# Parity of the gated-FFN elementwise stage in a software-pipelined pre-LN attention plus FP4 FFN kernel

A Trainium2 kernel in raw Bass, reviewed for correctness before it was run.

## The reference

~~~python
import numpy as np
import jax
import jax.numpy as jnp
def _softmax(x, axis=-1):
    return jax.nn.softmax(x, axis=axis)
def _gelu(x):
    return jax.nn.gelu(x, approximate=True)
def _silu(x):
    return jax.nn.silu(x)
def _sigmoid(x):
    return jax.nn.sigmoid(x)
def _layernorm(x, axis=-1, eps=1e-05):
    m = jnp.mean(x, axis=axis, keepdims=True)
    v = jnp.var(x, axis=axis, keepdims=True)
    return (x - m) / jnp.sqrt(v + eps)
def _scatter_add(tgt, idx, src, axis=0):
    return tgt.at[idx].add(src)
def _segment_sum(src, seg, n):
    return jax.ops.segment_sum(src, seg, n)
kernel_name = 'mk_seq_preln_d1_jaxref_r8_96ab4f'
def setup_inputs(seed: int=0):
    np.random.seed(seed)
    _w = jnp.asarray
    def _L0_attn_setup():
        import jax, jax.numpy as jnp
        import numpy as np
        BASE_THETA = 0.5
        K_DOP = 0.2
        K_NOR = 0.15
        K_SERO = 0.1
        DIM = 128
        key = jax.random.key(seed)
        ks = jax.random.split(key, 9)
        scale = 1.0 / np.sqrt(DIM)
        x = jax.random.normal(ks[0], (2, 256, DIM), dtype=jnp.float32)
        Wq = jax.random.normal(ks[1], (DIM, DIM), dtype=jnp.float32) * scale
        bq = jnp.zeros((DIM,), dtype=jnp.float32)
        Wk = jax.random.normal(ks[2], (DIM, DIM), dtype=jnp.float32) * scale
        bk = jnp.zeros((DIM,), dtype=jnp.float32)
        Wv = jax.random.normal(ks[3], (DIM, DIM), dtype=jnp.float32) * scale
        bv = jnp.zeros((DIM,), dtype=jnp.float32)
        Wo = jax.random.normal(ks[4], (DIM, DIM), dtype=jnp.float32) * scale
        bo = jnp.zeros((DIM,), dtype=jnp.float32)
        return {'x': x, 'Wq': Wq, 'bq': bq, 'Wk': Wk, 'bk': bk, 'Wv': Wv, 'bv': bv, 'Wo': Wo, 'bo': bo}
    _L0_attn_in = _L0_attn_setup()
    def _L0_ffn_setup():
        import jax, jax.numpy as jnp
        import numpy as np
        BLOCK = 16
        _GRID = jnp.array([0.0, 0.5, 1.0, 1.5, 2.0, 3.0, 4.0, 6.0], dtype=jnp.float32)
        _MID = jnp.array([0.25, 0.75, 1.25, 1.75, 2.5, 3.5, 5.0], dtype=jnp.float32)
        def fp4_quant_dequant(x):
            shape = x.shape
            xb = x.reshape(shape[:-1] + (shape[-1] // BLOCK, BLOCK))
            scale = jnp.max(jnp.abs(xb), axis=-1, keepdims=True) / 6.0
            scale = jnp.maximum(scale, jnp.float32(1e-12))
            xn = xb / scale
            idx = jnp.searchsorted(_MID, jnp.abs(xn))
            q = _GRID[idx] * jnp.sign(xn) * scale
            return q.reshape(shape)
        def fp4_linear(x, w):
            xq = fp4_quant_dequant(x)
            wq = fp4_quant_dequant(w)
            return jnp.einsum('bsk,nk->bsn', xq, wq)
        key = jax.random.key(seed)
        k1, k2, k3, k4 = jax.random.split(key, 4)
        H, I = (128, 352)
        x = jax.random.normal(k1, (4, 512, H), dtype=jnp.float32)
        w_gate = jax.random.normal(k2, (I, H), dtype=jnp.float32) * 0.02
        w_up = jax.random.normal(k3, (I, H), dtype=jnp.float32) * 0.02
        w_down = jax.random.normal(k4, (H, I), dtype=jnp.float32) * 0.02
        return {'x': x, 'w_gate': w_gate, 'w_up': w_up, 'w_down': w_down}
    _L0_ffn_in = _L0_ffn_setup()
    _d = {'L0_attn_x': _L0_attn_in['x'], 'L0_attn_Wq': _L0_attn_in['Wq'], 'L0_attn_bq': _L0_attn_in['bq'], 'L0_attn_Wk': _L0_attn_in['Wk'], 'L0_attn_bk': _L0_attn_in['bk'], 'L0_attn_Wv': _L0_attn_in['Wv'], 'L0_attn_bv': _L0_attn_in['bv'], 'L0_attn_Wo': _L0_attn_in['Wo'], 'L0_attn_bo': _L0_attn_in['bo'], 'L0_ffn_w_gate': _L0_ffn_in['w_gate'], 'L0_ffn_w_up': _L0_ffn_in['w_up'], 'L0_ffn_w_down': _L0_ffn_in['w_down']}
    _x0 = _d['L0_attn_x']
    _d['L0_attn_x'] = jax.random.normal(jax.random.fold_in(jax.random.key(seed), 1), (1, 2048, 128), dtype=_x0.dtype)
    del _x0
    return _d
def reference(L0_attn_x, L0_attn_Wq, L0_attn_bq, L0_attn_Wk, L0_attn_bk, L0_attn_Wv, L0_attn_bv, L0_attn_Wo, L0_attn_bo, L0_ffn_w_gate, L0_ffn_w_up, L0_ffn_w_down):
    def _L0_attn_ref(x, Wq, bq, Wk, bk, Wv, bv, Wo, bo):
        import jax, jax.numpy as jnp
        import numpy as np
        BASE_THETA = 0.5
        K_DOP = 0.2
        K_NOR = 0.15
        K_SERO = 0.1
        DIM = 128
        q = jnp.einsum('bsd,ed->bse', x, Wq) + bq
        k = jnp.einsum('bsd,ed->bse', x, Wk) + bk
        v = jnp.einsum('bsd,ed->bse', x, Wv) + bv
        qk = jnp.einsum('bsd,btd->bst', q, k)
        theta = BASE_THETA + K_DOP * jax.nn.sigmoid(qk) + K_NOR * jnp.tanh(qk) + K_SERO * jax.nn.relu(qk)
        attn = jax.nn.softmax(theta, axis=-1)
        out = jnp.einsum('bst,btd->bsd', attn, v)
        return jnp.einsum('bsd,ed->bse', out, Wo) + bo
    def _L0_ffn_ref(x, w_gate, w_up, w_down):
        import jax, jax.numpy as jnp
        import numpy as np
        BLOCK = 16
        _GRID = jnp.array([0.0, 0.5, 1.0, 1.5, 2.0, 3.0, 4.0, 6.0], dtype=jnp.float32)
        _MID = jnp.array([0.25, 0.75, 1.25, 1.75, 2.5, 3.5, 5.0], dtype=jnp.float32)
        def fp4_quant_dequant(x):
            shape = x.shape
            xb = x.reshape(shape[:-1] + (shape[-1] // BLOCK, BLOCK))
            scale = jnp.max(jnp.abs(xb), axis=-1, keepdims=True) / 6.0
            scale = jnp.maximum(scale, jnp.float32(1e-12))
            xn = xb / scale
            idx = jnp.searchsorted(_MID, jnp.abs(xn))
            q = _GRID[idx] * jnp.sign(xn) * scale
            return q.reshape(shape)
        def fp4_linear(x, w):
            xq = fp4_quant_dequant(x)
            wq = fp4_quant_dequant(w)
            return jnp.einsum('bsk,nk->bsn', xq, wq)
        gate = fp4_linear(x, w_gate)
        y = fp4_linear(x, w_up)
        h = jax.nn.silu(gate) * y
        return fp4_linear(h, w_down)
    x = L0_attn_x
    x = x + _L0_attn_ref(_layernorm(x, axis=-1), L0_attn_Wq, L0_attn_bq, L0_attn_Wk, L0_attn_bk, L0_attn_Wv, L0_attn_bv, L0_attn_Wo, L0_attn_bo)
    x = x + _L0_ffn_ref(_layernorm(x, axis=-1), L0_ffn_w_gate, L0_ffn_w_up, L0_ffn_w_down)
    return x
_drawn_inputs = setup_inputs
def setup_inputs(seed=0):
    import zlib
    import numpy as np
    out = dict(_drawn_inputs(seed))
    spreads = {'L0_attn_bq': (0.0, 0.8),
     'L0_attn_bk': (0.0, 0.8),
     'L0_attn_bv': (0.0, 0.1),
     'L0_attn_bo': (0.0, 0.1)}
    factors = {'L0_ffn_w_gate': 5.615, 'L0_ffn_w_up': 5.352, 'L0_ffn_w_down': 5.367}
    for name, (base, spread) in spreads.items():
        noise = np.random.default_rng([zlib.crc32(name.encode()), seed]).standard_normal(out[name].shape)
        drawn = base * np.exp(spread * noise) if base else spread * noise
        out[name] = jnp.asarray(drawn.astype(out[name].dtype))
    for name, factor in factors.items():
        out[name] = (out[name] * factor).astype(out[name].dtype)
    return out
~~~

## The kernel before

This version read memory that it had not written, or went out of bounds:

~~~text
RuntimeError: Attempt to read data for sbuf tensor tg (id: 57) accessed memory that's uninitialized
~~~

~~~python
import concourse.bass as bass
from concourse import mybir
from contextlib import ExitStack
def preln_attention_fp4_ffn_kernel(nc, x, Wq, bq, Wk, bk, Wv, bv, Wo, bo, w_gate, w_up, w_down, out):
    fp32, fp16 = mybir.dt.float32, mybir.dt.float16
    ALU, ACT, AX = mybir.AluOpType, mybir.ActivationFunctionType, mybir.AxisListType
    P = 128
    S, D = x.shape[1], x.shape[2]
    NT = S // P
    INNER = w_gate.shape[0]
    BLOCK = 16
    WROWS = 88
    WT = INNER // WROWS
    QC = D + INNER
    HALF = S // 2
    BANK = 512
    EPS = 1e-5
    LAST = 5
    SHRINK = 1.0 - 2.0 ** -22
    MAGIC = 2.0 ** 22
    FLOOR = 1.25
    x_rows = x[0, :, :].rearrange("(p i) d -> p i d", i=NT)
    out_rows = out[0, :, :].rearrange("(p i) d -> p i d", i=NT)
    ctx = ExitStack()
    with ctx:
        def sb(name, shape, dt=fp32):
            return ctx.enter_context(nc.sbuf_tensor(name, shape, dt))
        def sem(name):
            return ctx.enter_context(nc.semaphore(name))
        x_sb = sb("x_sb", [P, NT, D])
        xbo = sb("xbo", [P, NT, D])
        w_in = sb("w_in", [P, 4, D])
        bias_col = sb("bias_col", [P, 3])
        bo_rows = sb("bo_rows", [P, D])
        ident = sb("ident", [P, P])
        minus_half = sb("minus_half", [P, NT])
        stats1 = sb("stats1", [P, NT, 6])
        mv1 = sb("mv1", [P, NT, 2])
        rstd1 = sb("rstd1", [P, NT])
        xnT_hi = sb("xnT_hi", [P, S], fp16)
        xnT_lo = sb("xnT_lo", [P, S], fp16)
        wT_hi = sb("wT_hi", [P, 3, D], fp16)
        wT_lo = sb("wT_lo", [P, 3, D], fp16)
        woT = sb("woT", [P, D])
        kT_hi = sb("kT_hi", [P, S], fp16)
        kT_lo = sb("kT_lo", [P, S], fp16)
        qT_hi = sb("qT_hi", [P, S], fp16)
        qT_lo = sb("qT_lo", [P, S], fp16)
        vo = sb("vo", [P, NT, D])
        wgu_in = sb("wgu_in", [WROWS, 2 * WT, D])
        wd_in = sb("wd_in", [P, INNER])
        wgu_q = sb("wgu_q", [WROWS, 2 * WT, D])
        wgu_a = sb("wgu_a", [WROWS, 2 * WT, D])
        wd_q = sb("wd_q", [P, INNER])
        wd_a = sb("wd_a", [P, INNER])
        wgu_s = sb("wgu_s", [WROWS, 3, 2 * WT * D // BLOCK])
        wd_s = sb("wd_s", [P, 3, INNER // BLOCK])
        wguT = sb("wguT", [P, 2, INNER])
        wdT = sb("wdT", [P, 3, P])
        th1 = sb("th1", [P, 2, S])
        th2 = sb("th2", [P, 2, S])
        rl = sb("rl", [P, 2, S])
        rmax = sb("rmax", [P, 2, 2])
        nbias = sb("nbias", [P, 2])
        theta = sb("theta", [P, 2, S])
        prob = sb("prob", [P, 2, S])
        den = sb("den", [P, 2])
        rden = sb("rden", [P, 2])
        probT = sb("probT", [P, 2, S])
        xn = probT[:, 0, :].rearrange("p (i d) -> p i d", d=D)
        vT = prob[:, 0, :]
        x2 = sb("x2", [P, D])
        st2 = sb("st2", [P, 6])
        mv2 = sb("mv2", [P, 2])
        ve2 = sb("ve2", [P, 1])
        rs2 = sb("rs2", [P, 1])
        qsrc = sb("qsrc", [P, 2, QC])
        qsc = sb("qsc", [P, 3, QC // BLOCK])
        qv = sb("qv", [P, QC])
        qa = sb("qa", [P, QC])
        qdst = sb("qdst", [P, 2, BANK])
        ffT = sb("ffT", [P, 2, BANK])
        tg = sb("tg", [P, 2, INNER])
        ga = sb("ga", [P, INNER])
        yo = sb("yo", [P, 2, D])
        ps = ctx.enter_context(nc.psum_tensor("ps", [P, 8, BANK], fp32))
        flat = ps[:, :, :].rearrange("p b n -> p (b n)")
        scores = [flat[:, 0:HALF], flat[:, HALF:S]]
        RING = 4
        ps_pv, ps_dn = ps[:, 6, 0:D], ps[:, 7, 0:D]
        ps_gate, ps_up = ps[:, 2, 0:INNER], ps[:, 3, 0:INNER]
        s_xin = [sem(f"s_xin{c}") for c in range(4)]
        s_w = sem("s_w")
        s_bias = sem("s_bias")
        s_bo = sem("s_bo")
        s_wgu = sem("s_wgu")
        s_wd = sem("s_wd")
        s_store = sem("s_store")
        s_zero = sem("s_zero")
        s_ident = sem("s_ident")
        s_ln1 = sem("s_ln1")
        s_rstd1 = sem("s_rstd1")
        s_xn = sem("s_xn")
        s_xbo = sem("s_xbo")
        s_job = sem("s_job")
        s_up_hi = sem("s_up_hi")
        s_up_lo = sem("s_up_lo")
        s_wq = sem("s_wq")
        s_qk = sem("s_qk")
        s_tanh = sem("s_tanh")
        s_relu = sem("s_relu")
        s_nb = sem("s_nb")
        s_u = sem("s_u")
        s_theta = sem("s_theta")
        s_exp = sem("s_exp")
        s_pt = sem("s_pt")
        s_ptc = sem("s_ptc")
        s_pv = sem("s_pv")
        s_x2 = sem("s_x2")
        s_keep = sem("s_keep")
        s_c = sem("s_c")
        s_ve = sem("s_ve")
        s_rs = sem("s_rs")
        s_q = sem("s_q")
        s_abs = sem("s_abs")
        s_wabs = sem("s_wabs")
        s_xhq = sem("s_xhq")
        s_ft = sem("s_ft")
        s_fc = sem("s_fc")
        s_gate = sem("s_gate")
        s_up = sem("s_up")
        s_tg = sem("s_tg")
        s_ga = sem("s_ga")
        s_h = sem("s_h")
        s_dn = sem("s_dn")
        s_y = sem("s_y")
        block = ctx.enter_context(nc.Block())
        def wait(eng, s, v):
            if not (isinstance(v, int) and v <= 0):
                eng.wait_ge(s, v)
        def tile(t, i):
            return t[:, bass.ds(i, 1), :].rearrange("p a n -> p (a n)")
        def quant_cols(live):
            return slice(0 if live(2) else D, QC if live(4) else D)
        def slots(eng, body):
            first, pairs = LAST + 1, (NT - LAST - 1) // 2
            for j in range(first):
                body(j, j % 2, lambda off, j=j: 0 <= j - off < NT)
            with eng.Fori(first, first + 2 * pairs - 1, 2) as j:
                body(j, 0, lambda off: True)
                body(j + 1, 1, lambda off: True)
            for j in range(first + 2 * pairs, NT + LAST):
                body(j, j % 2, lambda off, j=j: 0 <= j - off < NT)
        JOBS = 24
        HAS_LO = [n <= 12 for n in range(JOBS)]
        def lo_done(n):
            return sum(HAS_LO[:n + 1])
        @block.sync
        def _(sp):
            for c in range(4):
                sp.dma_start(x_sb[:, 4 * c:4 * c + 4, :], x_rows[:, 4 * c:4 * c + 4, :]).then_inc(s_xin[c], 16)
            sp.dma_start(bo_rows[:, :], bo.rearrange("(a n) -> a n", a=1).broadcast_to([P, D])).then_inc(s_bo, 16)
            for a, w in enumerate((w_gate, w_up)):
                sp.dma_start(wgu_in[:, WT * a:WT * a + WT, :],
                             w.rearrange("(t p) k -> p t k", p=WROWS)).then_inc(s_wgu, 16)
            sp.dma_start(wd_in[:, :], w_down).then_inc(s_wd, 16)
            def body(j, par, live):
                if live(5):
                    sp.wait_ge(s_y, j - 5 + 1)
                    sp.dma_start(tile(out_rows, j - 5), yo[:, par ^ 1, :]).then_inc(s_store, 16)
            slots(sp, body)
            sp.wait_ge(s_store, 16 * NT)
        @block.gpsimd
        def _(pool):
            nc.gpsimd.memset(ident[:, :], 0.0).then_inc(s_zero, 1)
            pool.wait_ge(s_zero, 1)
            nc.gpsimd.affine_select(out=ident[:, :], in_=ident[:, :], compare_op=ALU.not_equal, fill=1.0,
                                    base=0, pattern=[[-1, P]], channel_multiplier=1).then_inc(s_ident, 1)
            nc.gpsimd.memset(minus_half[:, :], -0.5)
            nc.gpsimd.memset(qdst[:, :, QC:BANK], 0.0).then_inc(s_zero, 1)
            pool.wait_ge(s_zero, 2)
            for c in range(4):
                pool.wait_ge(s_ln1, 9 * (c + 1))
                nc.gpsimd.tensor_tensor(rstd1[:, 4 * c:4 * c + 4], mv1[:, 4 * c:4 * c + 4, 1],
                                        minus_half[:, 0:4], ALU.pow).then_inc(s_rstd1, 1)
            pool.wait_ge(s_bo, 16)
            for i in range(NT):
                if i % 4 == 0:
                    pool.wait_ge(s_xin[i // 4], 16)
                nc.gpsimd.tensor_tensor(xbo[:, i, :], x_sb[:, i, :], bo_rows[:, :], ALU.add).then_inc(s_xbo, 1)
            def body(j, par, live):
                if live(2):
                    pool.wait_ge(s_ve, j - 2 + 1)
                    wait(pool, s_c, 4 * (j - 2))
                    nc.gpsimd.tensor_tensor(rs2[:, :], ve2[:, :], minus_half[:, 0:1], ALU.pow).then_inc(s_rs, 1)
                if live(0):
                    wait(pool, s_exp, j - 1)
                    for h in range(2):
                        pool.wait_ge(s_u, 2 * j + h + 1)
                        cols = slice(h * HALF, (h + 1) * HALF)
                        nc.gpsimd.tensor_tensor(theta[:, par, cols], rl[:, par, cols], th1[:, par, cols],
                                                ALU.add).then_inc(s_theta, 1)
            slots(pool, body)
        @block.scalar
        def _(act):
            for n, w in enumerate((Wk, Wq, Wv, Wo)):
                act.dma_start(w_in[:, n, :], w).then_inc(s_w, 16)
            for n, b in enumerate((bk, bq, bv)):
                act.dma_start(bias_col[:, n:n + 1], b.rearrange("(p a) -> p a", a=1)).then_inc(s_bias, 16)
            for n in range(JOBS):
                if n == 21:
                    act.wait_ge(s_wq, 4)
                    nc.scalar.activation(wgu_a[:, :, :], wgu_q[:, :, :], ACT.Abs, scale=MAGIC).then_inc(s_wabs, 1)
                    act.wait_ge(s_wq, 11)
                    nc.scalar.activation(wd_a[:, :], wd_q[:, :], ACT.Abs, scale=MAGIC).then_inc(s_wabs, 1)
                act.wait_ge(s_job, n + 1)
                bank = ps[:, n % 8, :]
                if n == 0:
                    nc.scalar.copy(wT_hi[:, :, :], bank[:, 0:3 * D].rearrange("p (w n) -> p w n", w=3))
                    ins = nc.scalar.copy(woT[:, :], bank[:, 3 * D:4 * D])
                elif n < 5:
                    ins = nc.scalar.copy(xnT_hi[:, (n - 1) * BANK:n * BANK], bank)
                elif n < 17:
                    kind, g = divmod(n - 5, 4)
                    dst = (kT_hi, qT_hi, vT)[kind]
                    if n == 5:
                        act.wait_ge(s_bias, 48)
                    ins = nc.scalar.activation(dst[:, g * BANK:(g + 1) * BANK], bank, ACT.Identity,
                                               bias=bias_col[:, kind:kind + 1])
                elif n < 21:
                    g = n - 17
                    ins = nc.scalar.copy(vo[:, 4 * g:4 * g + 4, :], bank.rearrange("p (i n) -> p i n", i=4))
                elif n < 23:
                    ins = nc.scalar.copy(wguT[:, n - 21, :], bank[:, 0:INNER])
                else:
                    nc.scalar.copy(wdT[:, 0:2, :], bank[:, 0:2 * P].rearrange("p (t n) -> p t n", t=2))
                    ins = nc.scalar.copy(wdT[0:INNER - 2 * P, 2, :], bank[0:INNER - 2 * P, 2 * P:3 * P])
                ins.then_inc(s_up_hi, 1)
            def tanhs(j, par, h):
                cols = slice(h * HALF, (h + 1) * HALF)
                act.wait_ge(s_qk, 2 * j + h + 1)
                wait(act, s_theta, 2 * (j - 2) + h + 1)
                nc.scalar.activation(th1[:, par, cols], scores[h], ACT.Tanh, scale=0.5)
                nc.scalar.activation(th2[:, par, cols], scores[h], ACT.Tanh).then_inc(s_tanh, 1)
            def evacuate(j, par, g):
                act.wait_ge(s_pt, 4 * (j - 1) + g + 1)
                if g == 0:
                    wait(act, s_pv, j - 2)
                bank = RING + (par + g + (g > 1)) % 2
                nc.scalar.copy(probT[:, par, g * BANK:(g + 1) * BANK], ps[:, bank, :]).then_inc(s_ptc, 1)
            def body(j, par, live):
                if live(1):
                    act.wait_ge(s_theta, 2 * j)
                    act.wait_ge(s_nb, j)
                    wait(act, s_pt, 4 * (j - 2))
                    wait(act, s_x2, j - 2)
                    nc.scalar.activation(prob[:, par ^ 1, :], theta[:, par ^ 1, :], ACT.Exp, scale=0.1,
                                         bias=nbias[:, par ^ 1:(par ^ 1) + 1],
                                         accum_out=den[:, par ^ 1:(par ^ 1) + 1]).then_inc(s_exp, 1)
                if live(0):
                    tanhs(j, par, 0)
                if live(1):
                    evacuate(j, par, 0)
                    evacuate(j, par, 1)
                if live(3) or live(5):
                    act.wait_ge(s_ft, j - 2)
                    bank = ps[:, RING + par, :]
                    lo, hi = (0 if live(3) else D), (BANK if live(5) else D)
                    wait(act, s_up, j - 4 if live(3) else NT)
                    wait(act, s_dn, j - 6)
                    nc.scalar.copy(ffT[:, par, lo:hi], bank[:, lo:hi]).then_inc(s_fc, 1)
                if live(0):
                    tanhs(j, par, 1)
                if live(1):
                    evacuate(j, par, 2)
                if live(2) or live(4):
                    act.wait_ge(s_q, 6 * (j - 2) + 4)
                    cols = quant_cols(live)
                    nc.scalar.activation(qa[:, cols], qv[:, cols], ACT.Abs, scale=MAGIC).then_inc(s_abs, 1)
                if live(1):
                    evacuate(j, par, 3)
                if live(3):
                    act.wait_ge(s_gate, j - 2)
                    wait(act, s_ga, j - 4)
                    nc.scalar.activation(tg[:, par, :], ps_gate, ACT.Tanh, scale=0.5).then_inc(s_tg, 1)
            slots(act, body)
        @block.vector
        def _(dve):
            def over(t, nb):
                return t.rearrange("p (b a) -> p b a", a=1).broadcast_to([t.shape[0], nb, BLOCK])
            def blocks(t):
                return t.rearrange("p (b e) -> p b e", e=BLOCK)
            def quantize(src, sc, v, a, dst, steps, base, magnitudes, count, done):
                amax, scale, inv = sc[:, 0, :], sc[:, 1, :], sc[:, 2, :]
                nb = src.shape[1] // BLOCK
                nc.vector.tensor_reduce(amax, blocks(src), AX.X, ALU.max, apply_absolute_value=True).then_inc(steps, 1)
                yield
                dve.wait_ge(steps, base + 1)
                nc.vector.tensor_scalar(scale, amax, 1.0 / 6.0, 1e-12, ALU.mult, ALU.max).then_inc(steps, 1)
                yield
                dve.wait_ge(steps, base + 2)
                nc.vector.reciprocal(inv, scale).then_inc(steps, 1)
                yield
                dve.wait_ge(steps, base + 3)
                nc.vector.scalar_tensor_tensor(out=blocks(v), in0=blocks(src), scalar=SHRINK, in1=over(inv, nb),
                                               op0=ALU.mult, op1=ALU.mult).then_inc(steps, 1)
                yield
                dve.wait_ge(magnitudes, count)
                nc.vector.scalar_tensor_tensor(out=v, in0=a, scalar=FLOOR * MAGIC, in1=v,
                                               op0=ALU.max, op1=ALU.add).then_inc(steps, 1)
                yield
                dve.wait_ge(steps, base + 5)
                nc.vector.scalar_tensor_tensor(out=v, in0=a, scalar=FLOOR * MAGIC, in1=v,
                                               op0=ALU.max, op1=ALU.subtract).then_inc(steps, 1)
                yield
                dve.wait_ge(steps, base + 6)
                nc.vector.scalar_tensor_tensor(out=blocks(dst), in0=blocks(v), scalar=-1.0, in1=over(scale, nb),
                                               op0=ALU.mult, op1=ALU.mult).then_inc(done, 1)
                yield
            for c in range(4):
                dve.wait_ge(s_xin[c], 16)
                for i in range(4 * c, 4 * c + 4):
                    nc.vector.bn_stats(stats1[:, i, :], x_sb[:, i, :]).then_inc(s_ln1, 1)
                for i in range(4 * c, 4 * c + 4):
                    dve.wait_ge(s_ln1, 9 * c + i % 4 + 1)
                    nc.vector.bn_aggr(mv1[:, i, :], stats1[:, i, :]).then_inc(s_ln1, 1)
                dve.wait_ge(s_ln1, 9 * c + 8)
                nc.vector.tensor_scalar(mv1[:, 4 * c:4 * c + 4, 1], mv1[:, 4 * c:4 * c + 4, 1], EPS, None,
                                        ALU.add).then_inc(s_ln1, 1)
            for i in range(NT):
                dve.wait_ge(s_rstd1, i // 4 + 1)
                nc.vector.tensor_scalar(xn[:, i, :], x_sb[:, i, :], mv1[:, i, 0:1], rstd1[:, i:i + 1],
                                        ALU.subtract, ALU.mult).then_inc(s_xn, 1)
            for n in range(JOBS):
                if not HAS_LO[n]:
                    continue
                dve.wait_ge(s_up_hi, n + 1)
                bank = ps[:, n % 8, :]
                if n == 0:
                    ins = nc.vector.tensor_tensor(wT_lo[:, :, :], bank[:, 0:3 * D].rearrange("p (w n) -> p w n", w=3),
                                                  wT_hi[:, :, :], ALU.subtract)
                elif n < 5:
                    cols = slice((n - 1) * BANK, n * BANK)
                    ins = nc.vector.tensor_tensor(xnT_lo[:, cols], bank, xnT_hi[:, cols], ALU.subtract)
                else:
                    kind, g = divmod(n - 5, 4)
                    hi, lo = ((kT_hi, kT_lo), (qT_hi, qT_lo))[kind]
                    cols = slice(g * BANK, (g + 1) * BANK)
                    ins = nc.vector.scalar_tensor_tensor(out=lo[:, cols], in0=bank, scalar=bias_col[:, kind:kind + 1],
                                                         in1=hi[:, cols], op0=ALU.add, op1=ALU.subtract)
                ins.then_inc(s_up_lo, 1)
            dve.wait_ge(s_wgu, 32)
            dve.wait_ge(s_wd, 16)
            def rows(t):
                return t[:, :, :].rearrange("p t k -> p (t k)")
            gu = quantize(rows(wgu_in), wgu_s, rows(wgu_q), rows(wgu_a), rows(wgu_q), s_wq, 0, s_wabs, 1, s_wq)
            dn = quantize(wd_in[:, :], wd_s, wd_q[:, :], wd_a[:, :], wd_q[:, :], s_wq, 7, s_wabs, 2, s_wq)
            for chain in (gu, dn):
                for _ in chain:
                    pass
            def relu(j, par, h):
                cols = slice(h * HALF, (h + 1) * HALF)
                dve.wait_ge(s_tanh, 2 * j + h + 1)
                wait(dve, s_theta, 2 * (j - 2) + h + 1)
                if h == 0:
                    wait(dve, s_nb, j - 1)
                nc.vector.tensor_scalar(rl[:, par, cols], scores[h], 0.0, None, ALU.max, ALU.max,
                                        accum_out=rmax[:, par, h:h + 1]).then_inc(s_relu, 1)
            def tanh_sum(j, par, h):
                cols = slice(h * HALF, (h + 1) * HALF)
                dve.wait_ge(s_tanh, 2 * j + h + 1)
                nc.vector.scalar_tensor_tensor(out=th1[:, par, cols], in0=th2[:, par, cols], scalar=1.5,
                                               in1=th1[:, par, cols], op0=ALU.mult, op1=ALU.add).then_inc(s_u, 1)
            def stage_c(i, par):
                b = 4 * i
                dve.wait_ge(s_pv, i + 1)
                if isinstance(i, int):
                    dve.wait_ge(s_xbo, i + 1)
                nc.vector.reciprocal(rden[:, par:par + 1], den[:, par:par + 1]).then_inc(s_c, 1)
                yield
                dve.wait_ge(s_c, b + 1)
                nc.vector.scalar_tensor_tensor(out=x2[:, :], in0=ps_pv, scalar=rden[:, par:par + 1],
                                               in1=tile(xbo, i), op0=ALU.mult, op1=ALU.add).then_inc(s_x2, 1)
                yield
                dve.wait_ge(s_x2, i + 1)
                nc.vector.tensor_scalar(tile(xbo, i), x2[:, :], 1.0, None, ALU.mult).then_inc(s_keep, 1)
                nc.vector.bn_stats(st2[:, :], x2[:, :]).then_inc(s_c, 1)
                yield
                dve.wait_ge(s_c, b + 2)
                yield
                nc.vector.bn_aggr(mv2[:, :], st2[:, :]).then_inc(s_c, 1)
                yield
                dve.wait_ge(s_c, b + 3)
                nc.vector.tensor_scalar(ve2[:, :], mv2[:, 1:2], EPS, None, ALU.add).then_inc(s_ve, 1)
                yield
                dve.wait_ge(s_rs, i + 1)
                nc.vector.tensor_scalar(qsrc[:, par, 0:D], x2[:, :], mv2[:, 0:1], rs2[:, :],
                                        ALU.subtract, ALU.mult).then_inc(s_c, 1)
                yield
            def stage_d(i, par):
                dve.wait_ge(s_tg, i + 1)
                nc.vector.scalar_tensor_tensor(out=ga[:, :], in0=tg[:, par, :], scalar=1.0, in1=ps_gate,
                                               op0=ALU.add, op1=ALU.mult).then_inc(s_ga, 1)
                dve.wait_ge(s_ga, i + 1)
                dve.wait_ge(s_up, i + 1)
                nc.vector.scalar_tensor_tensor(out=qsrc[:, par ^ 1, D:QC], in0=ga[:, :], scalar=0.5, in1=ps_up,
                                               op0=ALU.mult, op1=ALU.mult).then_inc(s_h, 1)
            def body(j, par, live):
                def chain():
                    if live(2):
                        yield from stage_c(j - 2, par)
                        dve.wait_ge(s_c, 4 * (j - 1))
                    if live(4):
                        dve.wait_ge(s_h, j - 3)
                    if live(2) or live(4):
                        wait(dve, s_ft, j - 3)
                        c = quant_cols(live)
                        yield from quantize(qsrc[:, par, c], qsc[:, :, c.start // BLOCK:c.stop // BLOCK], qv[:, c],
                                            qa[:, c], qdst[:, par, c], s_q, 6 * (j - 2), s_abs, j - 1, s_xhq)
                steps = chain()
                def advance(count):
                    for _ in range(count):
                        next(steps, None)
                if live(0):
                    relu(j, par, 0)
                advance(4)
                if live(0):
                    relu(j, par, 1)
                    dve.wait_ge(s_relu, 2 * j + 2)
                    wait(dve, s_exp, j - 1)
                    nc.vector.tensor_scalar(nbias[:, par:par + 1], rmax[:, par, 0:1], rmax[:, par, 1:2], -0.1,
                                            ALU.max, ALU.mult).then_inc(s_nb, 1)
                advance(5)
                if live(0):
                    tanh_sum(j, par, 0)
                advance(10)
                if live(0):
                    tanh_sum(j, par, 1)
                if live(3):
                    stage_d(j - 3, par ^ 1)
                if live(5):
                    dve.wait_ge(s_dn, j - 4)
                    dve.wait_ge(s_keep, j - 4)
                    wait(dve, s_store, 16 * (j - 6))
                    nc.vector.tensor_tensor(yo[:, par ^ 1, :], ps_dn, tile(xbo, j - 5), ALU.add).then_inc(s_y, 1)
            slots(dve, body)
        @block.tensor
        def _(pe):
            def bank_free(n):
                if n >= 8:
                    pe.wait_ge(s_up_hi, n - 7)
                    if HAS_LO[n - 8]:
                        pe.wait_ge(s_up_lo, lo_done(n - 8))
            pe.wait_ge(s_ident, 1)
            pe.wait_ge(s_w, 64)
            for w in range(4):
                ins = nc.tensor.transpose(ps[:, 0, w * D:(w + 1) * D], w_in[:, w, :], ident[:, :])
            ins.then_inc(s_job, 1)
            for g in range(4):
                for i in range(4 * g, 4 * g + 4):
                    pe.wait_ge(s_xn, i + 1)
                    ins = nc.tensor.transpose(ps[:, 1 + g, (i % 4) * P:(i % 4 + 1) * P], xn[:, i, :], ident[:, :])
                ins.then_inc(s_job, 1)
            for n in range(5, 17):
                kind, g = divmod(n - 5, 4)
                bank_free(n)
                pe.wait_ge(s_up_lo, 2 + g)
                cols = slice(g * BANK, (g + 1) * BANK)
                for k, (w, xt) in enumerate(((wT_hi, xnT_hi), (wT_lo, xnT_hi), (wT_hi, xnT_lo))):
                    ins = nc.tensor.matmul(ps[:, n % 8, :], w[:, kind, :], xt[:, cols], start=k == 0, stop=k == 2)
                ins.then_inc(s_job, 1)
            for n in range(17, 21):
                g = n - 17
                bank_free(n)
                pe.wait_ge(s_up_hi, 14 + g)
                for i in range(4 * g, 4 * g + 4):
                    ins = nc.tensor.matmul(ps[:, n % 8, (i % 4) * D:(i % 4 + 1) * D], vT[:, i * P:(i + 1) * P],
                                           woT[:, :], start=True, stop=True)
                ins.then_inc(s_job, 1)
            for n in range(21, 23):
                bank_free(n)
                pe.wait_ge(s_wq, 7)
                for t in range(WT):
                    ins = nc.tensor.transpose(ps[:, n % 8, t * WROWS:(t + 1) * WROWS], wgu_q[:, (n - 21) * WT + t, :],
                                              ident[0:WROWS, 0:WROWS])
                ins.then_inc(s_job, 1)
            bank_free(23)
            pe.wait_ge(s_wq, 14)
            for t in range(3):
                m = min(P, INNER - t * P)
                ins = nc.tensor.transpose(ps[0:m, 23 % 8, t * P:(t + 1) * P], wd_q[:, t * P:t * P + m], ident[:, :])
            ins.then_inc(s_job, 1)
            pe.wait_ge(s_up_hi, JOBS)
            pe.wait_ge(s_up_lo, lo_done(JOBS - 1))
            def scores_half(j, h):
                wait(pe, s_tanh, 2 * (j - 1) + h + 1)
                wait(pe, s_relu, 2 * (j - 1) + h + 1)
                if h == 1:
                    wait(pe, s_h, j - 3)
                cols = bass.ts(j, P)
                for q, k, first, last in ((qT_hi, kT_hi, True, False), (qT_hi, kT_lo, False, False),
                                          (qT_lo, kT_hi, False, True)):
                    for b in range(HALF // BANK):
                        c = slice(b * BANK, (b + 1) * BANK)
                        kc = slice(h * HALF + b * BANK, h * HALF + (b + 1) * BANK)
                        ins = nc.tensor.matmul(scores[h][:, c], q[:, cols], k[:, kc], start=first, stop=last)
                ins.then_inc(s_qk, 1)
            def transposes(j, par, g, after):
                if g == 0:
                    pe.wait_ge(s_exp, j)
                after()
                bank = RING + (par + g + (g > 1)) % 2
                for t in range(4 * g, 4 * g + 4):
                    ins = nc.tensor.transpose(ps[:, bank, (t % 4) * P:(t % 4 + 1) * P],
                                              prob[:, par ^ 1, t * P:(t + 1) * P], ident[:, :])
                ins.then_inc(s_pt, 1)
            def values(j, par, half):
                if half == 0:
                    wait(pe, s_x2, j - 1)
                for t in range(8 * half, 8 * half + 8):
                    if t % 4 == 0:
                        pe.wait_ge(s_ptc, 4 * (j - 1) + t // 4 + 1)
                    ins = nc.tensor.matmul(ps_pv, probT[:, par, t * P:(t + 1) * P], vo[:, t, :],
                                           start=t == 0, stop=t == NT - 1)
                if half == 1:
                    ins.then_inc(s_pv, 1)
            def body(j, par, live):
                if live(0):
                    scores_half(j, 0)
                if live(1):
                    transposes(j, par, 0, lambda: wait(pe, s_ptc, 4 * (j - 2) + 3))
                    transposes(j, par, 1, lambda: wait(pe, s_ptc, 4 * (j - 2) + 4))
                if live(0):
                    scores_half(j, 1)
                if live(3) or live(5):
                    if live(1):
                        pe.wait_ge(s_ptc, 4 * (j - 1) + 1)
                    else:
                        pe.wait_ge(s_ptc, 4 * NT)
                        pe.wait_ge(s_fc, j - 3)
                    bank = RING + par
                    pe.wait_ge(s_xhq, j - 2)
                    if isinstance(j, int):
                        pe.wait_ge(s_zero, 2)
                    for t in range(0 if live(3) else 1, 4 if live(5) else 1):
                        ins = nc.tensor.transpose(ps[:, bank, t * P:(t + 1) * P], qdst[:, par ^ 1, t * P:(t + 1) * P],
                                                  ident[:, :])
                    ins.then_inc(s_ft, 1)
                if live(1):
                    transposes(j, par, 2, lambda: pe.wait_ge(s_ptc, 4 * (j - 1) + 2))
                    transposes(j, par, 3, lambda: wait(pe, s_fc, j - 2 if live(3) or live(5) else 0) or
                               pe.wait_ge(s_ptc, 4 * (j - 1) + 1))
                if live(1):
                    values(j, par, 0)
                if live(3) or live(5):
                    pe.wait_ge(s_fc, j - 2)
                if live(3):
                    wait(pe, s_h, j - 3)
                    pe.wait_ge(s_relu, 2 * j + 2 if live(0) else 2 * NT)
                    nc.tensor.matmul(ps_gate, ffT[:, par, 0:D], wguT[:, 0, :], start=True, stop=True).then_inc(s_gate, 1)
                    nc.tensor.matmul(ps_up, ffT[:, par, 0:D], wguT[:, 1, :], start=True, stop=True).then_inc(s_up, 1)
                if live(5):
                    wait(pe, s_y, j - 5)
                    for t in range(3):
                        m = min(P, INNER - t * P)
                        ins = nc.tensor.matmul(ps_dn, ffT[0:m, par, D + t * P:D + (t + 1) * P], wdT[0:m, t, :],
                                               start=t == 0, stop=t == 2)
                    ins.then_inc(s_dn, 1)
                if live(1):
                    values(j, par, 1)
            slots(pe, body)
_INS = ['L0_attn_x', 'L0_attn_Wq', 'L0_attn_bq', 'L0_attn_Wk', 'L0_attn_bk', 'L0_attn_Wv', 'L0_attn_bv',
        'L0_attn_Wo', 'L0_attn_bo', 'L0_ffn_w_gate', 'L0_ffn_w_up', 'L0_ffn_w_down']
_OUTS = [((1, 2048, 128), 'float32')]
def kernel(**inputs):
    import numpy as _np
    import concourse.bacc as _bacc
    from concourse import mybir as _mybir
    from concourse.bass_utils import run_bass_kernel_spmd as _run
    nc = _bacc.Bacc("TRN2", target_bir_lowering=False, num_devices=1)
    arrays, args = {}, []
    for name in _INS:
        a = _np.ascontiguousarray(inputs[name])
        arrays[f"in_{name}_dram"] = a
        args.append(nc.dram_tensor(f"in_{name}_dram", a.shape, _mybir.dt.from_np(a.dtype), kind="ExternalInput").ap())
    for i, (shape, dtype) in enumerate(_OUTS):
        dt = _mybir.dt.from_np(_np.dtype(dtype))
        args.append(nc.dram_tensor(f"out_{i}_dram", shape, dt, kind="ExternalOutput").ap())
    preln_attention_fp4_ffn_kernel(nc, *args)
    r = _run(nc, [arrays], core_ids=[0])
    got = tuple(r.results[0][f"out_{i}_dram"] for i in range(len(_OUTS)))
    return got[0]
~~~

## The change

The kernel runs sixteen 128-token tiles through a six-deep software pipeline: scores, softmax, values, second layer norm and FP4 quantisation, gate/up, and the down projection. Hand-written semaphores connect the five engines. The edit passes the trip's own parity to the stage that forms silu(gate)·up. That stage then reads the `tg` slot ScalarE filled in the same trip and writes the `qsrc` slot the next trip quantises.

~~~diff
--- before.py
+++ after.py
@@ -436,9 +436,9 @@
                 advance(10)
                 if live(0):
                     tanh_sum(j, par, 1)
                 if live(3):
-                    stage_d(j - 3, par ^ 1)
+                    stage_d(j - 3, par)
                 if live(5):
                     dve.wait_ge(s_dn, j - 4)
                     dve.wait_ge(s_keep, j - 4)
                     wait(dve, s_store, 16 * (j - 6))
~~~

## The check

The check is the build for the chip, then a run in the instruction-level simulator with its race detector on. The run must end, and the outputs must be finite and agree with the reference within bounds. The ways it can end:

A. it passes
B. a data race: two accesses to the same memory (SBUF, PSUM or DRAM) that nothing orders, a PSUM bank conflict among them
C. a semaphore race: a wait that different increments can meet, or an increment or clear that is not ordered with a wait and can change what the wait sees
D. deadlock or hang: instructions wait on each other for ever, whether the build finds the cycle, the simulator stops, or the run times out
E. NaN or inf turns up in an output or on the way
F. wrong values: finite, but they differ from the reference by more than the check allows
G. a read of memory that was never written or still holds another tile's data, or an access out of bounds
H. the build refuses the kernel: no space, an operand or instruction that the hardware rules do not allow, or a check of the builder such as low-precision accumulation
I. the chip stops the program with an error

## The review, before the run

**The changed call.** At trip j ScalarE writes `tg[:, par, :]` with par = j%2. `stage_d(j - 3, par)` now reads that slot after `dve.wait_ge(s_tg, i + 1)`.
- First use is j=3: ScalarE writes slot 1 and VectorE reads slot 1. The old call read slot 0, which explains the earlier error.
- The output goes to `qsrc[:, par ^ 1, D:QC]`, slot (j+1)%2. Trip j+1 quantises `qsrc[:, par, c]` in that slot for tile (j+1)-4 = j-3, after `dve.wait_ge(s_h, j - 3)`. Trip 3 writes slot 0 and trip 4 reads slot 0 over 0:480, so no column is unwritten.
- `tg` is reused at j+2. `wait(act, s_ga, j - 4)` covers the read of trip j-2, tile j-5, whose count is j-4.

**Trips.** The static trips are 0..5, the loop covers 6..15 in pairs, and the tail is 16..20. Loop parities match j%2. `advance` makes 4+5+10 steps against 14 yields, so every chain drains.

**PSUM.**
- Banks 2/3 hold scores half 1, then gate/up. Gate waits for `s_relu` 2j+2, which follows ScalarE's tanh. The next half 1 waits for `s_h` ≥ j-3, the previous trip's stage_d. Safe.
- Banks 4/5: g0 uses par, g1 par^1, the FFN transpose par, g2 par^1, g3 par. The waits `4*(j-2)+3`, `+4`, `4*(j-1)+1`, `4*(j-1)+2` and `s_fc` ≥ j-2 each name the preceding evacuation of that bank.
- Bank 6: `s_pv` before the read, `s_x2` ≥ j-1 before reuse. Bank 7: `s_dn` and `s_y` ≥ j-5. The interleaved groups sit in separate banks, so one start flag cannot clear another group's bits.
- ScalarE and VectorE never read one score bank together, because relu waits on `s_tanh`.

**SBUF reuse.**
- `prob`: `s_pt` ≥ 4(j-2). `probT`: `s_pv` ≥ j-2. `theta`: `s_exp` ≥ j-1.
- `th1`, `th2`, `rl`: `s_theta`, which follows `s_u`. `den`: `s_x2` ≥ j-2.
- `ffT`: `s_up` ≥ j-4 and `s_dn` ≥ j-6. `qdst`: `s_ft` ≥ j-3.
- `qdst` columns 480..511 are zeroed under `s_zero`, so the fourth transpose block is defined.
- `xbo` has no `s_xbo` wait inside the loop. GpSimd finishes all sixteen rows before its first `theta`, and `s_pv` depends on that.

**Counts.** `s_c` gains 4 per tile and `s_q` 6 per quantise. `s_xhq` reaches 18 over trips 2..19, as trip 20 needs. `s_ft` and `s_fc` reach 18 over trips 3..20.

**Deadlock.** Within trip j, VectorE's x2 precedes PE's values. ScalarE's Abs follows VectorE's fourth quantise step, which needs earlier trips, `s_rs` and, ahead of it in VectorE's order, the tanhs of the same trip, which ScalarE issues before its Abs. Gate needs `s_fc` and `s_relu`, both available before stage_d waits for `s_tg`. No cycle was found, including in the tail, where `s_ptc` ≥ 64 and `s_relu` ≥ 32 replace the per-trip waits.

**Numerics.** The exponent 0.1·(tanh(q/2)+1.5·tanh(q)+relu) equals theta up to a constant that softmax removes. (tg+1)·gate·0.5·up is silu(gate)·up. The 2^22 trick rounds in steps of 0.5, 1 and 2 by binade, and `SHRINK` sends ties down as searchsorted does. Rare FP4 boundary flips from the fp16 hi/lo products should stay small.

**Least trusted place.** It is `wait(dve, s_store, 16 * (j - 6))`. The store of tile j-6 may be in flight when this wait asks for tile j-7, and both increment one semaphore. The Trainium skill's DMA page says such a count can be filled by the later transfer. On chip timing, a store has about a whole trip to finish before the next is issued. Both stores also go out in order from SP, so the detector most likely accepts the count, but no line of code closes this. Some VectorE reuse (`qv` between quantise chains) also relies on in-order completion within the engine, as much of this code does.

Chances: A 75%, B 6%, C 7%, D 2%, E 1%, F 6%, G 2%, H 0.5%, I 0.5%.

Forecast: A.

## The result

The version failed with a semaphore race.

~~~text
SemaphoreRace: DVE (I-2187) waits for semaphore $109 s_store >= 16, which can be met by SP (I-61) (incremented it to 16) and also by SP (I-76) (incremented it to 32): on hardware the wait may pass after either.
~~~

## The repair

A later version passed the same check. Against the failing version:

~~~diff
--- before.py
+++ after.py
@@ -95,7 +95,7 @@
         s_bo = sem("s_bo")
         s_wgu = sem("s_wgu")
         s_wd = sem("s_wd")
-        s_store = sem("s_store")
+        s_store = [sem(f"s_store{n}") for n in range(2)]
         s_zero = sem("s_zero")
         s_ident = sem("s_ident")
         s_ln1 = sem("s_ln1")
@@ -167,9 +167,10 @@
             def body(j, par, live):
                 if live(5):
                     sp.wait_ge(s_y, j - 5 + 1)
-                    sp.dma_start(tile(out_rows, j - 5), yo[:, par ^ 1, :]).then_inc(s_store, 16)
+                    sp.dma_start(tile(out_rows, j - 5), yo[:, par ^ 1, :]).then_inc(s_store[par ^ 1], 16)
             slots(sp, body)
-            sp.wait_ge(s_store, 16 * NT)
+            for n in range(2):
+                sp.wait_ge(s_store[n], 16 * NT // 2)
         @block.gpsimd
         def _(pool):
             nc.gpsimd.memset(ident[:, :], 0.0).then_inc(s_zero, 1)
@@ -441,7 +442,7 @@
                 if live(5):
                     dve.wait_ge(s_dn, j - 4)
                     dve.wait_ge(s_keep, j - 4)
-                    wait(dve, s_store, 16 * (j - 6))
+                    wait(dve, s_store[par ^ 1], 8 * (j - 6 + par))
                     nc.vector.tensor_tensor(yo[:, par ^ 1, :], ps_dn, tile(xbo, j - 5), ALU.add).then_inc(s_y, 1)
             slots(dve, body)
         @block.tensor
~~~

## Why

**The fault.** All output stores count on one semaphore, while VectorE wants to know about one particular store.
- SP issues `sp.dma_start(tile(out_rows, j - 5), yo[:, par ^ 1, :]).then_inc(s_store, 16)` after waiting only on `sp.wait_ge(s_y, j - 5 + 1)`. It does not wait on `s_store` until its last line, so a second store may start while the first is in flight.
- VectorE, before it overwrites a `yo` slot, runs `wait(dve, s_store, 16 * (j - 6))`.

**The arithmetic.** The slot is `par ^ 1`.

| Trip | Tile | Slot | `s_store` wait |
|---|---|---|---|
| 5 | 0 | 0 | integer -16, skipped |
| 6 | 1 | 1 | 0 |
| 7 | 2 | 0 | 16 |

Trip 7 is the only trip that asks for 16, so the reported DVE wait belongs to it. The wait is meant to prove that tile 0's store has finished reading slot 0.

SP's first store (tile 0) takes the count to 16 and its second (tile 1) takes it to 32. These are the two SP increments in the message. Tile 1's store may start once `s_y` reaches 2, which VectorE posts at the end of its own trip 6. The waits VectorE meets between that post and its trip-7 `s_store` wait concern compute. None of them puts tile 1's store after that wait. Both stores can therefore be outstanding when VectorE asks for 16, and either one's increments can satisfy it. The same overlap recurs on later trips.

**Relation to the edit.** `stage_d(j - 3, par)` does not touch `s_store`, and the store lines are the same in both versions. The earlier version stopped on `tg`, and the new run got as far as this wait. The repair leaves the new `stage_d` call in place and passes, so the edit itself was sound.

**The repair.** It makes one semaphore per `yo` slot and increments `s_store[par ^ 1]`.

Tile 2's store on semaphore 0 needs `s_y` ≥ 3. VectorE posts that only after its trip-7 wait on semaphore 0, so at most one uncollected store exists per semaphore. Tile 1's store now counts on semaphore 1 and cannot meet the wait.

The threshold `8 * (j - 6 + par)` is sixteen times the number of earlier stores from that slot:
- Trip 7 gives 16 (tile 0).
- Trip 8 gives 16 (tile 1).
- Trip 9 gives 32 (tiles 0 and 2).
- Trip 20 gives 112 (seven odd tiles, 1 to 13).

The form uses no division of the loop value. Each slot stores eight tiles, so the closing waits ask for 128.

This is a cure: the wait now proves that the wanted store is complete. All the changed lines belong to it. The semaphore list, the increment and the slot wait carry the fix, and the closing loop follows from splitting the semaphore.

Waiting for `16 * (j - 5)` on the single semaphore would also remove the ambiguity, at the price of draining tile j-6's store first (not run).

**Not settled.** The failing run does not show whether its output values would have been right.

## On a chip

It can do harm on a chip, in a narrow window: the Trainium skill's DMA page says a store's 16 increments come from SDMA engines that finish independently, and that two transfers in flight on one semaphore can fill each other's count. VectorE could then overwrite a `yo` slot that a slow engine is still reading, and output rows of the older tile would receive a later tile's values. That page reports stale reads from this pattern in another program; nothing shown measures it on this kernel, where the slow engine would still have to be reading about two trips after its store was issued.

## The review in hindsight

The review named the right line and mechanism: it called `wait(dve, s_store, 16 * (j - 6))` the least trusted place, said tile j-6's store may be in flight, and cited the page on shared counts. It then forecast A and gave C 7%.

The step that went wrong is "Both stores also go out in order from SP, so the detector most likely accepts the count". That takes issue order for completion order, which the cited page denies. The appeal to "about a whole trip to finish" is a timing argument, and a race detector asks what is ordered, not what is likely. The review admitted that "no line of code closes this", which under its own survey left the suspicion open.

The code would have settled it. SP's body waits only on `s_y`, so tile 1's store can be outstanding when trip 7 asks for 16. The kernel's other DMA semaphores show the contrast: `s_w`, `s_bias` and `s_wgu` each gather several transfers but are waited on at their full totals (64, 48, 32), while `s_xin` has one semaphore per chunk. `s_store` alone is waited on at a partial count.

## What to carry to other kernels

For each DMA semaphore, list the transfers that can be outstanding at each wait. A wait below the total count of all the transfers that may by then have been issued on the semaphore does not by itself prove that one chosen transfer has finished, even if one engine issued them all in order. Give each buffer slot its own semaphore, and check that a slot's next transfer cannot start until the wait for its previous one has passed. When an edit clears an early failure, check the waits of later trips afresh, since the earlier run may never have reached them.
